# A change to a kernel

A Trainium2 kernel in Tile. Each change is traced through the code before it is run; then its result is given, and at the end why.

## The inputs

From the reference program:

~~~python
kernel_name = 'mk_conv_attn_hybrid_d2_conv_nchw128_f0d9c6'
~~~

The reference program's inputs, by name, type and shape:

~~~text
x: float32 [4, 128, 64, 64]
L0_conv_Wq: float32 [64, 128]
L0_conv_sq: float32 [64]
L0_conv_bq: float32 [64]
L0_conv_Wk: float32 [64, 128]
L0_conv_sk: float32 [64]
L0_conv_bk: float32 [64]
L0_conv_Wvg: float32 [256, 128]
L0_conv_svg: float32 [256]
L0_conv_bvg: float32 [256]
L0_conv_Wp: float32 [128, 128]
L0_conv_sp: float32 [128]
L0_conv_bp: float32 [128]
L1_attn_W: float32 [128, 128]
L1_attn_b: float32 [128]
L1_ffn_W: float32 [128, 128]
L1_ffn_V: float32 [128, 128]
L1_ffn_gamma: float32 [128]
L1_ffn_beta: float32 [128]
~~~

## The kernel

This version passes the check below. Parts that the changes do not touch are left out, as marked.

~~~python
from collections import deque
from contextlib import ExitStack
from functools import partial
import concourse.bass as bass
import concourse.tile as tile
from concourse import mybir
from concourse.masks import make_identity
from concourse._compat import with_exitstack
F32 = mybir.dt.float32
I32 = mybir.dt.int32
AF = mybir.ActivationFunctionType
ALU = mybir.AluOpType
AX = mybir.AxisListType
PSUM = bass.MemoryType.PSUM
DRAM = bass.MemoryType.DRAM
P = 128
B, C, N = 4, 128, 4096
DQ = 64
SCALE = DQ ** -0.5
GROUP = 4
NT = N // P
EPS_GN, EPS_LN, EPS_BN = 1e-5, 1e-5, 1e-5
QB = 512
NB = N // QB
NQ = QB // P
PAIRS = NT // 2
LAG = 2
SHIFT = 48.0
L, W = 32, 10
G = N // L
GB = QB // L
DEN_LO, DEN_HI = 2.0**-60, 2.0**100
TOL = 2.0**-18
SQ, BQ, SK, BK, SG, BG, GAMMA, BETA = range(8)
# ... lines 35 to 43 left out
):
# ... lines 45 to 47 left out
    const = ctx.enter_context(tc.tile_pool(name="const", bufs=1))
    dram = ctx.enter_context(tc.tile_pool(name="dram", bufs=1, space=DRAM))
    wxs_d = dram.tile([B, P, L // 2, G, 2], F32, name="wxs_d")
    t_d = dram.tile([B, NB, P, 4, NQ, 32], F32, name="t_d")
    turn_d = [dram.tile([P, QB], F32, name=f"turn{i}_d") for i in range(8)]
    t2_d = dram.tile([B, C, N], F32, name="t2_d")
    wx_d = dram.tile([B, C, N], F32, name="wx_d")
    w = const.tile([P, 8 * P], F32, name="w")
    w_q, w_k, w_v, w_g, w_p, w_a, w_f, v_t = (w[:, bass.ts(i, P)] for i in range(8))
    par = const.tile([P, 8], F32, name="par")
    bpc = const.tile([P, 1], F32, name="bpc")
    bc = const.tile([P, 4, P], F32, name="bc")
    def load():
        nc.sync.dma_start(w, wts)
        nc.sync.dma_start(par, cols)
        for i in (0, 1):
            nc.sync.dma_start(bc[:, i, :], rows[i, :].partition_broadcast(P))
        nc.sync.dma_start(bpc, rows[3:4, :].rearrange("a p -> p a"))
        for i in (2, 3):
            nc.sync.dma_start(bc[:, i, :], rows[i, :].partition_broadcast(P))
    def col(i):
        return par[:, i : i + 1]
    ident = const.tile([P, P], F32, name="ident")
    make_identity(nc, ident)
    gavg = const.tile([P, P], F32, name="gavg")
# ... lines 73 to 82 left out
    quart = const.tile([P, P], F32, name="quart")
# ... lines 84 to 94 left out
    own = const.tile([P, 4], F32, name="own")
    nc.vector.tensor_reduce(own, ident.rearrange("p (a i) -> p a i", a=4), AX.X, ALU.add)
    mhalf = const.tile([P, NQ], F32, name="mhalf")
    nc.gpsimd.memset(mhalf, -0.5)
    ones = const.tile([P, 1], F32, name="ones")
    nc.gpsimd.memset(ones, 1.0)
    shift = const.tile([P, 1], F32, name="shift")
    nc.gpsimd.memset(shift, -SHIFT)
    w_vs, w_ps = w_v, w_p
    par2 = const.tile([P, 2], F32, name="par2")
    def scales():
        nc.vector.tensor_mul(w_v, w_v, bc[:, 0, :])
        nc.vector.tensor_mul(w_p, w_p, bc[:, 2, :])
        nc.vector.tensor_scalar(par2, par[:, SG : BG + 1], 0.5, None, ALU.mult)
    def shifts():
        nc.vector.tensor_scalar(bpc, bpc, -1.0, None, ALU.add)
    def inv_sqrt(dst, var, eps):
        n = dst.shape[1]
        nc.gpsimd.tensor_scalar(dst, var, eps, None, ALU.add)
        nc.gpsimd.tensor_tensor(dst, dst, mhalf[:, :n], ALU.pow)
    par_ok = const.tile([P, 4], F32, name="par_ok")
    fast(
# ... lines 117 to 121 left out
    with ExitStack() as st:
        ps = st.enter_context(tc.tile_pool(name="ps_f", bufs=1, space=PSUM))
        bad = const.tile([1, 1], I32, name="bad")
        n_ok = ps.tile([1, 1], F32, tag="f", name="n_ok")
# ... lines 126 to 134 left out
class Work:
    def __init__(self):
        self.now = 0
        self.chains = []
    def __len__(self):
        return len(self.chains)
    def add(self, tasks, behind=1, alone=False, first=False):
        before = [c for c in self.chains if not c["alone"]]
        chain = dict(
            tasks=deque(tasks), ready=self.now + tasks[0][0], count=0, behind=behind, alone=alone,
            before=before[-1] if before and not alone and not first else None,
        )
        self.chains.insert(0 if first else len(self.chains), chain)
    def may(self, c):
        b = c["before"]
        if c["ready"] > self.now:
            return False
        if b is None or not b["tasks"]:
            return True
        return c["behind"] is not None and b["count"] > c["count"] + c["behind"]
    def step(self, c):
        task = c["tasks"].popleft()[1]
        c["count"] += 1
        if c["tasks"]:
            c["ready"] = self.now + c["tasks"][0][0]
        else:
            self.chains.remove(c)
        task()
    def run(self):
        for c in self.chains:
            if self.may(c):
                self.step(c)
                return True
        return False
    def force(self):
        self.step(self.chains[0])
# ... lines 171 to 173 left out
):
    nc = tc.nc
    keep_ctx = ExitStack()
    keep = keep_ctx.enter_context(tc.tile_pool(name="keep", bufs=1))
    bn_st = keep.tile([P, B * NB, 6], F32, name="bn_st")
    den_all = keep.tile([P, 2 * B * NT], F32, name="den_all")
    mv = keep.tile([P, 2], F32, name="bn_mv")
    gain = keep.tile([P, 1], F32, name="gain")
    bias = keep.tile([P, 1], F32, name="bias")
    first_y = keep.tile([P, 1], F32, name="first_y")
    half = keep.tile([P, 1], F32, name="half")
    nc.gpsimd.memset(half, 0.5)
    first_bias = keep.tile([P, 1], F32, name="first_bias")
    with ExitStack() as st:
        big = st.enter_context(tc.tile_pool(name="big", bufs=1))
        ep = st.enter_context(tc.tile_pool(name="ep", bufs=4))
        accp = st.enter_context(tc.tile_pool(name="accp", bufs=1))
        work = st.enter_context(tc.tile_pool(name="work", bufs=1))
        stat = st.enter_context(tc.tile_pool(name="stat", bufs=4))
        ps_o = keep_ctx.enter_context(tc.tile_pool(name="ps_o", bufs=3, space=PSUM))
        ps_m = keep_ctx.enter_context(tc.tile_pool(name="ps_m", bufs=1, space=PSUM))
        scores_ctx = ExitStack()
        ps_s = scores_ctx.enter_context(tc.tile_pool(name="ps_s", bufs=2, space=PSUM))
        ahead: deque = deque()
        pending = Work()
        def nothing():
            if ahead:
                ahead.popleft()()
        done = set()
        def flush(until=None):
            while pending and until not in done:
                pending.force()
        def attention(score_mm, bias, scale, weigh, finish, need):
            fifo: deque = deque()
            o = None
            def pop():
                nonlocal o
                n, p, e, acc = fifo.popleft()
                if p == 0:
                    o = None
                o = weigh(o, n, p, e)
                if p == PAIRS - 1:
                    finish(n, o, acc)
            for n in range(NB):
                acc = first = None
                for p in range(PAIRS):
                    need(n, p)
                    ps = ps_s.tile([P, 2, QB], F32, tag="s", name="ps")
# ... lines 222 to 224 left out
                    e = ep.tile([P, 2, QB], F32, tag="e", name="e")
# ... lines 226 to 228 left out
                    elif p == 1:
                        acc = accp.tile([P, 2, QB], F32, tag="acc", name="acc", bufs=2)
                        nc.vector.tensor_tensor(acc, first, e, ALU.add)
                    else:
                        nc.vector.tensor_tensor(acc, acc, e, ALU.add)
                    fifo.append((n, p, e, acc))
                    if len(fifo) > LAG:
                        pop()
                        if p == 0:
                            pop()
                    if ahead:
                        ahead.popleft()()
                    else:
                        pending.run()
                    pending.now += 1
            while fifo:
                pop()
        def halves(lhsT, rhs):
            cols = rhs.shape[-1]
            m = ps_s.tile([P, 2, QB], F32, tag="s", name="m2")
            for r in range(2):
                rs = bass.ts(r, DQ)
                nc.tensor.matmul(m[:, r, :cols], lhsT=lhsT[rs], rhs=rhs[rs], start=True, stop=True)
            return m[:, 0, :cols], m[:, 1, :cols]
        def turn_out(blocks, dst):
            d = work.tile([P, 4, NQ, 32], F32, tag="d", name="d", bufs=2)
            turned = nc.vector.transpose(d.rearrange("q a j i -> q j a i"), blocks)
            if n_moves == 1:
                tc.keep_in_program_order(turned)
            for f in range(4):
                nc.sync.dma_start(
                    dst.rearrange("(a i) m -> i a m", a=4)[:, :, bass.ts(f, P)],
                    d[bass.ts(f, 32)].rearrange("i a j k -> i a (j k)"),
                )
        def move(blocks, dst):
            nonlocal n_moves
            via = turn_d[n_moves % len(turn_d)]
            n_moves += 1
            turn_out(blocks, via)
            nc.sync.dma_start(dst, via)
        n_moves = 0
        def layernorm(src, dst):
            mv = stat.tile([P, NQ, 2], F32, tag="mv", name="mv")
            rstd = stat.tile([P, NQ], F32, tag="rstd", name="rstd")
            sums: deque = deque()
            for j in range(NQ):
                s6 = stat.tile([P, 6], F32, tag="s6", name="s6")
                nc.vector.bn_stats(s6, src[j])
                sums.append((mv[:, j, :], s6))
                if j > 0:
                    nc.vector.bn_aggr(*sums.popleft())
            nc.vector.bn_aggr(*sums.popleft())
            inv_sqrt(rstd, mv[:, :, 1], EPS_LN)
            for j in range(NQ):
                nc.vector.tensor_scalar(
                    dst[j], src[j], mv[:, j, 0:1], rstd[:, j : j + 1],
                    ALU.subtract, ALU.mult,
                )
        def tiles(t):
            return [t[:, :, j, :] for j in range(NQ)]
        def flat(t):
            return t.rearrange("q p j i -> q (p j i)")
        def quarters(t):
            return [t[:, j, :].rearrange("q (p i) -> q p i", p=4) for j in range(NQ)]
        def both(first, second):
            def run():
                first()
                second()
            return run
        def prepare(b, bank):
            nxt = keep.tile([P, 4 * N], F32, tag="next", name="nxt")
            xg, q = nxt[:, :N], nxt[:, N : 2 * N]
            v = nxt[:, 2 * N : 3 * N].rearrange("p (t c) -> p t c", c=P)
            k = nxt[:, 3 * N : 3 * N + N // 2]
            mv = stat.tile([P, 2], F32, tag="gmv", name="gmv", bufs=2)
            dev = stat.tile([P, 3], F32, tag="gdev", name="gdev", bufs=2)
            s6 = stat.tile([P, 8, 6], F32, tag="gs6", name="gs6", bufs=1)
# ... lines 306 to 308 left out
            def stats(i):
                for j in range(2 * i, 2 * i + 2):
                    nc.vector.bn_stats(s6[:, j, :], xg[:, bass.ts(j, 512)])
            def mean():
                nc.vector.bn_aggr(mv, s6.rearrange("p a b -> p (a b)"))
                m = ps_m.tile([P, 1], F32, tag="m", name="gm")
                nc.tensor.matmul(m, lhsT=gavg, rhs=mv[:, 0:1], start=True, stop=True)
                nc.vector.tensor_copy(dev[:, 0:1], m)
                nc.vector.tensor_sub(dev[:, 1:2], mv[:, 0:1], dev[:, 0:1])
                nc.vector.scalar_tensor_tensor(
                    dev[:, 1:2], dev[:, 1:2], dev[:, 1:2], mv[:, 1:2], ALU.mult, ALU.add
                )
            def variance():
                m = ps_m.tile([P, 1], F32, tag="m", name="gv")
                nc.tensor.matmul(m, lhsT=gavg, rhs=dev[:, 1:2], start=True, stop=True)
                nc.vector.tensor_copy(dev[:, 2:3], m)
                inv_sqrt(dev[:, 2:3], dev[:, 2:3], EPS_GN)
            def normalise(i):
                xs = xg[:, bass.ts(i, N // 8)]
                normed = nc.vector.tensor_scalar(
                    xs, xs, dev[:, 0:1], dev[:, 2:3], ALU.subtract, ALU.mult
                )
                if b == 0 and i % 4 > 0:
                    tc.keep_in_program_order(normed)
            def product(ch, m):
                nc.tensor.matmul(m, lhsT=wt["qk"], rhs=xg[:, bass.ts(ch, 512)], start=True, stop=True)
            lo, hi = slice(0, DQ), slice(DQ, P)
            def queries_of(ch, m):
                cs = bass.ts(ch, 512)
                nc.vector.tensor_scalar(
                    q[lo, cs], m[lo, :], par[lo, SQ : SQ + 1], par[lo, BQ : BQ + 1],
                    ALU.mult, ALU.add,
                )
                nc.scalar.activation(
                    q[hi, cs], m[lo, :], AF.Identity, bias=par[lo, BQ : BQ + 1],
                    scale=par[lo, SQ : SQ + 1],
                )
            def keys_of(ch, m, at=slice(0, 512)):
                ks = k[lo if ch < 4 else hi, bass.ts(ch % 4, 512)]
                nc.vector.tensor_scalar(
                    ks[:, at], m[hi, at], par[hi, SK : SK + 1], par[hi, BK : BK + 1],
                    ALU.mult, ALU.add,
                )
            def queries_keys(ch):
                m = bank(False)
                product(ch, m)
                queries_of(ch, m)
                keys_of(ch, m)
# ... lines 357 to 375 left out
            def values(ch):
# ... lines 377 to 387 left out
                nc.scalar.activation(vc, vc, AF.Tanh, scale=0.5)
                nc.vector.tensor_scalar(vc, vc, 0.5, 0.5, ALU.mult, ALU.add)
            def gate(ch):
                cs = bass.ts(ch, 512)
                m = bank(ch % 2 == 0)
                nc.tensor.matmul(m, lhsT=wt["g"], rhs=xg[:, cs], start=True, stop=True)
                nc.scalar.activation(
                    xg[:, cs], m, AF.Tanh, bias=par2[:, 1:2], scale=par2[:, 0:1]
                )
                nc.vector.tensor_scalar(xg[:, cs], xg[:, cs], 0.5, 0.5, ALU.mult, ALU.add)
            norm = [partial(stats, i) for i in range(4)] + [mean, variance]
            chunks = []
            for i in range(4):
                pair = (i, i + 4)
                chunks.append(
                    [partial(normalise, c) for c in pair] + [partial(queries_keys, c) for c in pair]
                    + [partial(values, c) for c in pair]
# ... lines 405 to 411 left out
        def layer0(b, gate, q, k, v, need):
            h = big.tile([P, NT, C], F32, tag="h", name="h")
            qt = big.tile([P, N], F32, tag="qt", name="qt")
            def score_mm(n, p, half):
                r = bass.ts(half, DQ)
                return k[r, bass.ts(p, P)], q[r, bass.ts(n, QB)]
            def weigh(o, n, p, e):
                if o is None:
                    o = [ps_o.tile([P, QB], F32, tag="o", name=f"o{r}") for r in range(2)]
                for h in range(2):
                    for r in range(2):
                        rs = bass.ts(r, DQ)
                        nc.tensor.matmul(
                            o[r], lhsT=v[rs, p + h * PAIRS, :], rhs=e[rs, h, :],
                            start=(p == 0 and h == 0), stop=(p == PAIRS - 1 and h == 1),
                        )
                return o
            def finish(n, o, acc):
                cs, ts = bass.ts(n, QB), bass.ts(n, NQ)
                og = work.tile([P, QB], F32, tag="og", name="og")
                nc.scalar.copy(og, o[1])
                nc.vector.tensor_tensor(og, o[0], og, ALU.add)
                nc.vector.tensor_tensor(og, og, gate[:, cs], ALU.mult)
                rinv = stat.tile([P, NQ], F32, tag="rinv", name="rinv")
                xb = work.tile([P, QB], F32, tag="xb", name="xb")
                t = work.tile([P, 4, NQ, 32], F32, tag="t", name="t", bufs=2)
                yt = work.tile([P, 4, NQ, 32], F32, tag="h2", name="yt")
# ... lines 439 to 442 left out
                sub = stat.tile([P, 4, NQ], F32, tag="sub", name="sub", bufs=2)
                def sums():
                    half, blocks = acc[:, 0, :], acc[:, 1, :]
                    nc.vector.tensor_tensor(half, half, blocks, ALU.add)
                    nc.vector.transpose(blocks, half)
                    nc.vector.tensor_reduce(
                        sub, blocks.rearrange("q (f j k) -> q f j k", j=NQ, f=4), AX.X, ALU.add
                    )
                    move(xb.rearrange("c (f j k) -> c j f k", j=NQ, f=4), flat(t))
                def denominators():
                    m0, m1 = halves(quart, sub.rearrange("q f j -> q (f j)"))
                    tot = stat.tile([P, 4, NQ], F32, tag="tot", name="tot", bufs=2)
# ... lines 455 to 457 left out
                    nc.vector.tensor_tensor(
                        tot, tot,
                        own.rearrange("q (f j) -> q f j", j=1).to_broadcast([P, 4, NQ]), ALU.mult,
                    )
                    den = den_all[:, b * NT + n * NQ : b * NT + (n + 1) * NQ]
                    nc.vector.tensor_reduce(den, tot.rearrange("q f j -> q j f"), AX.X, ALU.add)
                    nc.vector.reciprocal(rinv, den)
                def projection():
                    m0, m1 = halves(wt["ps"], og)
                    nc.scalar.copy(og, m1)
                    nc.vector.tensor_tensor(og, m0, og, ALU.add)
                    move(og.rearrange("c (f j k) -> c j f k", j=NQ, f=4), flat(yt))
                def tokens():
                    for j in range(NQ):
                        nc.vector.scalar_tensor_tensor(
                            t[:, :, j, :], yt[:, :, j, :], rinv[:, j : j + 1], t[:, :, j, :],
                            ALU.mult, ALU.add,
                        )
                    nc.sync.dma_start(t_d[b, n], t)
                    layernorm(tiles(t), quarters(h[:, ts, :]))
                    move(h[:, ts, :].rearrange("q j (p i) -> q j p i", p=4), qt[:, cs])
                    hn = h[:, ts, :].rearrange("q j c -> q (j c)")
                    nc.gpsimd.tensor_scalar(hn, hn, 1.0, None, ALU.add)
                    done.add((b, n))
                pending.add([(0, sums), (4, denominators), (2, projection), (4, tokens)], behind=None)
            attention(score_mm, None, SCALE, weigh, finish, need)
            return h, qt
        def layer1(b, h, qt):
            oacc = big.tile([P, NB, QB], F32, tag="oacc", name="oacc")
            dd = big.tile([P, 2, NQ * QB], F32, tag="dd", name="dd")
            tt = big.tile([P, 3, NQ * QB], F32, tag="tt", name="tt")
            fifo: deque = deque()
            own_turned: deque = deque()
            unsent: deque = deque()
            turned: deque = deque()
            clock = 0
            n_turned = 0
            parts = [0] * NB
            begun = set()
            def queries(n):
                cs = bass.ts(n, QB)
                m = ps_m.tile([P, QB], F32, tag="m", name="mq")
                moved = qt[:, cs].rearrange("c (p j k) -> c j p k", j=NQ, p=4)
                nc.tensor.matmul(m, lhsT=wt["a"], rhs=moved, start=True, stop=True)
                nc.scalar.copy(qt[:, cs], m)
# ... lines 503 to 520 left out
            def order(n):
                return [0, 1] if b == B - 1 and n == 0 else list(range(n, -1, -1))
            def turns(n, a):
                return a < n and not (b == B - 1 and n == 1)
            def upper(n, a):
                return a == n > 0
            STEPS = [[slice(0, 512), slice(512, 896)], [slice(0, 256), slice(256, 384)]]
            def columns(n, a, i, half, e):
                if upper(n, a):
                    j = 2 * i + half
                    return slice(j * P, QB), e.rearrange("p a b -> p (a b)")[:, STEPS[i][half]]
                return slice(0, QB), e[:, half, :]
            def packed(d, n, a):
                if upper(n, a):
                    return d[:, : 4 * 6 * 32].rearrange("q (f s j) -> q f s j", f=4, s=6)
                return d.rearrange("q (f b k j) -> q f b k j", f=4, b=NQ, k=NQ)
            def turn_tiles(n, a, i, e, d):
                if upper(n, a):
                    flat_e = e.rearrange("p a b -> p (a b)")
                    for at, s in (
                        ((slice(128, 256), slice(0, 1)), (slice(256, 512), slice(1, 4, 2)),
                         (slice(640, 896), slice(2, 5, 2)))
                        if i == 0 else ((slice(128, 256), slice(5, 6)),)
                    ):
                        nc.vector.transpose(
# ... lines 546 to 554 left out
            def send(n, a, d, t, queue, fs):
                size = (6 if upper(n, a) else 16) * 32
                for p in range(4):
                    for f in fs:
                        queue.dma_start(
                            t[bass.ts(f, 32), bass.ts(p, size)], d[bass.ts(p, 32), bass.ts(f, size)]
                        )
            def own_products():
                _, n, t, o = own_turned.popleft()
                assert any(f[0] == n for f in fifo)
                t = t[:, : 4 * 6 * 32].rearrange("q (p s k) -> q p s k", p=4, s=6)
                for j, s in ((3, 3), (2, 1), (1, 0)):
                    nc.tensor.matmul(
                        o[:, : j * P], lhsT=h[:, NQ * n + j, :],
                        rhs=t[:, :, s : s + j, :].rearrange("q p k j -> q k p j"),
                        start=False, stop=False,
                    )
            def direct():
                n, a, i, e, o = fifo.popleft()
                for half in range(2):
                    cols, es = columns(n, a, i, half, e)
                    nc.tensor.matmul(
                        o[:, cols], lhsT=h[:, NQ * a + 2 * i + half, :], rhs=es,
                        start=(a == order(n)[0] and i == 0 and half == 0),
                        stop=(a == order(n)[-1] and i == 1 and half == 1),
                    )
                if a == order(n)[-1] and i == 1:
                    part(n, o)
            def reversed_products():
                _, n, a, t = turned.popleft()
                ot = ps_o.tile([P, QB], F32, tag="o", name="ot")
                for j in range(NQ):
                    nc.tensor.matmul(
                        ot, lhsT=h[:, NQ * n + j, :],
                        rhs=t.rearrange("q (p b k j) -> q b k p j", p=4, b=NQ, k=NQ)[:, j],
                        start=(j == 0), stop=(j == NQ - 1),
                    )
                part(a, ot)
            def part(n, o):
                if n in begun:
                    nc.vector.tensor_tensor(oacc[:, n, :], oacc[:, n, :], o, ALU.add)
                else:
                    nc.vector.tensor_copy(oacc[:, n, :], o)
                begun.add(n)
                parts[n] += 1
                if parts[n] == NB - n - (b == B - 1 and n == 0):
                    finish(n)
            def finish_moved(n):
                cs = bass.ts(n, QB)
                rinv = stat.tile([P, NQ], F32, tag="rinv", name="rinv")
                t = ot = th = None
                def sums():
                    nonlocal t, ot
                    t = work.tile([P, 4, NQ, 32], F32, tag="t", name="t1", bufs=2)
                    nc.sync.dma_start(t, t_d[b, n])
                    ot = work.tile([P, 4, NQ, 32], F32, tag="og", name="otk")
                    move(oacc[:, n, :].rearrange("c (j f k) -> c j f k", j=NQ, f=4), flat(ot))
                def tokens():
                    nonlocal th
                    reciprocals(n, ot.rearrange("q p j i -> q j p i"), AX.XY, rinv)
                    for j in range(NQ):
                        nc.vector.scalar_tensor_tensor(
                            t[:, :, j, :], ot[:, :, j, :], rinv[:, j : j + 1], t[:, :, j, :],
                            ALU.mult, ALU.add,
                        )
                    h2 = work.tile([P, 4, NQ, 32], F32, tag="h2", name="h2m")
                    layernorm(tiles(t), tiles(h2))
                    th = work.tile([P, QB], F32, tag="th", name="thm")
                    move(h2.rearrange("q p j i -> q j p i"), th)
                    turn_out(t.rearrange("q p j i -> q j p i"), t2_d[b, :, cs])
                def inputs():
                    recurrence_inputs(n, th, ps_m.tile([P, QB], F32, tag="m", name="mw"))
                pending.add([(0, sums), (8, tokens), (8, inputs)])
            def reciprocals(n, o, axes, rinv):
                at = (B + b) * NT + n * NQ
                den = den_all[:, at : at + NQ]
                nc.vector.tensor_reduce(den, o, axes, ALU.add)
                nc.vector.tensor_scalar(den, den, 1.0 / C, None, ALU.mult)
                nc.vector.reciprocal(rinv, den)
            def recurrence_inputs(n, th, m):
                nc.tensor.matmul(m, lhsT=wt["f"], rhs=th, start=True, stop=True)
                nc.vector.bn_stats(bn_st[:, b * NB + n, :], m)
                m = m.rearrange("p (g i s) -> p i g s", i=L // 2, s=2)
                if b == B - 1 and n == 0:
                    last_inputs.append(m)
                elif b == B - 1:
                    nc.vector.tensor_copy(wxs[:, :, b, bass.ts(n, GB), :], m)
                else:
                    wx = work.tile([P, L // 2, GB, 2], F32, tag="wx", name="wx")
                    nc.vector.tensor_copy(wx, m)
                    nc.sync.dma_start(wxs_d[b, :, :, bass.ts(n, GB), :], wx)
            def finish(n):
# ... lines 647 to 649 left out
                rinv = stat.tile([P, NQ], F32, tag="rinv", name="rinv")
                t = work.tile([P, 4, NQ, 32], F32, tag="t", name="t1", bufs=2)
                if b == B - 1 and n == 0:
                    one, two = (ep.tile([P, 2, QB], F32, tag="e", name="last") for _ in range(2))
                    h2, t1 = (one[:, r, :].rearrange("q (j c) -> q j c", j=NQ) for r in range(2))
                    th = two[:, 0, :]
                    def bank():
                        return ps_o.tile([P, QB], F32, tag="o", name="ml")
                else:
                    h2 = work.tile([P, NQ, C], F32, tag="h2", name="h2")
                    th = work.tile([P, QB], F32, tag="th", name="th")
                    t1 = work.tile([P, NQ, C], F32, tag="og", name="t1b")
                    def bank():
                        return ps_m.tile([P, QB], F32, tag="m", name="m1")
                nc.sync.dma_start(t, t_d[b, n])
                def tokens():
                    m = bank().rearrange("q (j c) -> q j c", j=NQ)
                    for j in range(NQ):
                        nc.tensor.transpose(m[:, j, :], oacc[:, n, bass.ts(j, P)], ident)
                    if b == B - 1 and n == 0:
                        take_banks()
                    reciprocals(n, m, AX.X, rinv)
                    for j in range(NQ):
                        nc.vector.scalar_tensor_tensor(
                            t1[:, j, :].rearrange("q (p i) -> q p i", p=4),
                            m[:, j, :].rearrange("q (p i) -> q p i", p=4), rinv[:, j : j + 1],
                            t[:, :, j, :], ALU.mult, ALU.add,
                        )
                    layernorm(quarters(t1), quarters(h2))
                def result():
                    turn_out(t1.rearrange("q j (p i) -> q j p i", p=4), t2_d[b, :, cs])
                def turn():
                    m = bank()
                    for j in range(NQ):
                        nc.tensor.transpose(m[:, bass.ts(j, P)], h2[:, j, :], ident)
                    nc.scalar.copy(
                        th.rearrange("c (p j k) -> c j p k", j=NQ, p=4),
                        m.rearrange("c (j p k) -> c j p k", j=NQ, p=4),
                    )
                    result()
                def inputs():
                    recurrence_inputs(n, th, bank())
                if b == B - 1 and n == 0:
                    pending.add([(0, tokens)], first=True)
                    pending.add([(0, turn), (0, inputs)])
                elif b == B - 1 and n == 1:
                    pending.add([(0, tokens), (4, turn), (2, inputs)])
                elif b == B - 1 and n < 4:
                    pending.add([(0, tokens), (2, turn), (2, inputs)])
                else:
                    pending.add([(0, tokens), (8, turn), (2, inputs)])
            for n in [NB - 2, NB - 1] + list(range(NB - 3, -1, -1)):
                o = None
# ... lines 703 to 705 left out
                for a in order(n):
# ... lines 707 to 710 left out
                    for i in range(2):
                        ps = ps_s.tile([P, 2, QB], F32, tag="s", name="ps")
                        e = ep.tile([P, 2, QB], F32, tag="e", name="e")
                        if a == n == 0 and i == 1:
                            quarter(n, ps, e, before)
                        else:
                            width = 0
                            for half in range(2):
# ... lines 719 to 735 left out
                        if o is None:
                            o = ps_o.tile([P, QB], F32, tag="o", name="o")
                        if n == NB - 2 and i == 0 and a > 0:
                            queries(a - 1)
                        elif n == NB - 2 and a == 0 and i == 1:
                            flush((b, NB - 1))
                            queries(NB - 1)
                        fifo.append((n, a, i, e, o))
                        clock += 1
                        if own_turned and own_turned[0][0] <= clock:
                            own_products()
                        if len(fifo) > LAG:
                            direct()
                            if a == order(n)[0] and i == 0:
                                direct()
                        if turned and turned[0][0] <= clock:
                            reversed_products()
                        if not pending.run():
                            nothing()
                        pending.now += 2
                    if turns(n, a) or upper(n, a):
                        own = 3 if upper(n, a) else 2
                        send(n, a, d, t, nc.sync, range(own))
                        for f in range(own, NQ):
                            unsent.append(partial(send, n, a, d, t, nc.scalar, (f,)))
                    if upper(n, a):
                        own_turned.append((clock + 3, n, t, o))
                    elif turns(n, a):
                        turned.append((clock + 4, n, a, t))
            while unsent:
                unsent.popleft()()
            while fifo:
                direct()
            if b == B - 1:
                ordered.enter_context(tc.manual_schedule())
            for _ in turned:
                pending.add([(0, reversed_products)], alone=True)
        HB = B // 2
        banks = [[None] * 3 for _ in range(2)]
        last_inputs = []
        ordered = ExitStack()
        def mark(m, cols):
            nc.tensor.matmul(
                m[:, :cols], lhsT=ident, rhs=bc.rearrange("p a c -> p (a c)")[:, :cols],
                start=True, stop=True, skip_group_check=True,
            )
        def take_banks():
            scores_ctx.close()
            ps_r = keep_ctx.enter_context(tc.tile_pool(name="ps_r", bufs=1, space=PSUM))
            for i in (1, 2):
                for r in range(2):
                    banks[r][i] = ps_r.tile([P, QB], F32, tag=f"r{r}{i}", name="ps_r")
            banks[0][0] = ps_o.tile([P, QB], F32, tag="o", name="ps_r")
            banks[1][0] = ps_m.tile([P, QB], F32, tag="m", name="ps_r")
            for r in range(2):
                for i in range(3):
                    mark(banks[r][i], HB * G)
            busy(4)
        def busy(times):
            for _ in range(times):
                mark(banks[0][0], QB)
        def own_bank(_):
            return ps_m.tile([P, 512], F32, tag="m", name="mp")
        def first_bank(spare):
            return ps_o.tile([P, QB], F32, tag="o", name="po") if spare else own_bank(spare)
        parts0, norm, chunks, gates = prepare(0, first_bank)
        load()
        def warm(cols):
            m = ps_o.tile([P, QB], F32, tag="o", name="warm")
            nc.tensor.matmul(
                m[:, :cols], lhsT=ident, rhs=parts0[0][:, 1536 : 1536 + cols], start=True, stop=True
            )
# ... lines 808 to 823 left out
        def need(n, p):
            if n == 0:
                while p // 4 > 0 and n_ahead - len(ahead) < 4 * (p // 4):
                    ahead.popleft()()
        for b in range(B):
# ... lines 829 to 834 left out
            else:
                wxs = keep.tile([P, L // 2, B, G, 2], F32, tag="next", name="wxs")
# ... lines 837 to 850 left out
        nc.scalar.activation(first_y, shift, AF.Sigmoid)
        nc.vector.bn_aggr(mv, bn_st.rearrange("p a b -> p (a b)"))
        inv_sqrt(gain, mv[:, 1:2], EPS_BN)
        nc.vector.tensor_copy(wxs[:, :, B - 1, :GB, :], last_inputs[0])
        nc.vector.tensor_add(first_bias, of_half, col(BETA))
        nc.vector.tensor_mul(gain, gain, col(GAMMA))
        nc.vector.tensor_mul(bias, mv[:, 0:1], gain)
        nc.vector.tensor_sub(first_bias, first_bias, bias)
        nc.vector.tensor_sub(bias, col(BETA), bias)
    with ExitStack() as st:
        scan = st.enter_context(tc.tile_pool(name="scan", bufs=1))
        t2 = scan.tile([P, B, N], F32, name="t2s")
        for b in range(B):
            nc.sync.dma_start(t2[:, b, :], t2_d[b])
        y = scan.tile([P, L // 2, B, G, 2], F32, name="y")
        state = scan.tile([P, B, G + 1], F32, name="state")
# ... lines 867 to 869 left out
        def bank(k, s):
            return banks[s][k % 3][:, : HB * G].rearrange("p (b g) -> p b g", g=G)
        def at(tile_, i, bs):
            return tile_[:, i // 2, bs, :, i % 2]
        def preload(k):
            if k < len(steps):
                for s, bs in enumerate(halves):
                    nc.vector.tensor_scalar(bank(k, s), at(wxs, steps[k], bs), gain, None, ALU.mult)
        todo: deque = deque()
        preload(1)
        preload(2)
        for k, i in enumerate(steps):
            if k == 1:
                ordered.close()
            for s, bs in enumerate(halves):
                dst = state[:, bs, 1:] if k == W - 1 else at(y, i, bs)
                if k == 0:
                    nc.scalar.activation(dst, at(wxs, i, bs), AF.Sigmoid, bias=first_bias, scale=gain)
                    continue
                before = state[:, bs, :G] if k == W else at(y, i - 1, bs)
                nc.tensor.matmul(
                    bank(k, s), lhsT=wt["vt"], rhs=before, start=False, stop=True,
                    skip_group_check=True,
                )
                nc.scalar.activation(dst, bank(k, s), AF.Sigmoid, bias=bias)
            if k > 0:
                preload(k + 2)
            if k >= W:
                todo.extend((i - 3, b) for b in range(B) if i % 4 == 3)
                for j in range(len(todo) if i == L - 1 else min(1, len(todo))):
                    i0, b = todo.popleft()
                    to = t2[:, b, :].rearrange("p (g i s) -> p g i s", i=L // 2, s=2)
# ... lines 902 to 908 left out
        ok = scan.tile([P, 2, 2 * B * NT], F32, name="ok")
# ... lines 910 to 913 left out
        gap = scan.tile([P, B, G - 1], F32, name="gap")
# ... lines 915 to 920 left out
def general(tc, x, out, t2_d, wx_d, weights, col, par, bc, ident, gavg, inv_sqrt):
    nc = tc.nc
    w_q, w_k, w_vs, w_g, w_ps, w_a, w_f, v_t = weights
    QB = 256
    NQ = QB // P
    NB = N // QB
    KC = 1024
    NC = N // KC
    CS = 256
    LS = 128
    ctx = ExitStack()
    keep = ctx.enter_context(tc.tile_pool(name="gkeep", bufs=1))
    bn_st = keep.tile([P, B * NB, 6], F32, name="gbn_st")
    with ExitStack() as st:
        big = st.enter_context(tc.tile_pool(name="g_big", bufs=1))
        pp = st.enter_context(tc.tile_pool(name="g_pp", bufs=14))
        ptp = st.enter_context(tc.tile_pool(name="g_ptp", bufs=3))
        work = st.enter_context(tc.tile_pool(name="g_work", bufs=2))
        stat = st.enter_context(tc.tile_pool(name="g_stat", bufs=8))
        ps_s = st.enter_context(tc.tile_pool(name="g_ps_s", bufs=2, space=PSUM))
        ps_t = st.enter_context(tc.tile_pool(name="g_ps_t", bufs=2, space=PSUM))
        ps_o = st.enter_context(tc.tile_pool(name="g_ps_o", bufs=1, space=PSUM))
        ps_m = st.enter_context(tc.tile_pool(name="g_ps_m", bufs=1, space=PSUM))
        pending: deque = deque()
        def pop():
            if pending:
                pending.popleft()()
        def flush():
            while pending:
                pop()
        def attention(score_mm, scale, v, key_tile, finish):
            def scores(n, s):
                mx = stat.tile([P, NC], F32, tag="mx", name="mx")
                ls = stat.tile([P, NC], F32, tag="ls", name="ls")
                chunks = []
                for c in range(NC):
                    ps = ps_s.tile([P, 2, 512], F32, tag="s", name="ps")
# ... lines 958 to 960 left out
                    p = pp.tile([P, KC], F32, tag="p", name="p")
                    nc.vector.tensor_scalar(
                        p, ps.rearrange("p a b -> p (a b)"), scale, None, ALU.mult, ALU.max,
                        accum_out=mx[:, c : c + 1],
                    )
                    chunks.append(p)
                    pop()
                nmax = stat.tile([P, 1], F32, tag="nmax", name="nmax")
# ... lines 969 to 973 left out
                rinv = stat.tile([P, 1], F32, tag="rinv", name="rinv")
# ... lines 975 to 977 left out
            def weigh(o, probs, s, alone):
                pairs = [(c, j) for c in (2 * s, 2 * s + 1) for j in range(0, KC // P, 2)]
                ready: deque = deque()
                def products():
                    c, j, pt = ready.popleft()
                    for i in range(2):
                        nc.tensor.matmul(
                            o, lhsT=v[:, key_tile(c, j + i), :], rhs=pt[:, i, :],
                            start=(c == 0 and j + i == 0),
                            stop=(c == NC - 1 and j + i == KC // P - 1),
                        )
                for m, (c, j) in enumerate(pairs):
                    tp = ps_t.tile([P, 2, QB], F32, tag="t", name="tp")
# ... lines 991 to 995 left out
                    pt = ptp.tile([P, 2, QB], F32, tag="pt", name="pt")
                    if m % 2:
                        nc.scalar.copy(pt, tp)
                    else:
                        nc.vector.tensor_copy(pt, tp)
                    ready.append((c, j, pt))
                    if len(ready) > 1:
                        products()
# ... lines 1004 to 1008 left out
            for n in range(NB + 1):
                now = []
                for s in range(NQ):
                    if n < NB:
                        now.append(scores(n, s))
                    if before is not None:
                        if s == 0:
                            o = ps_o.tile([P, QB], F32, tag="o", name="o")
# ... lines 1017 to 1020 left out
        def layernorm(src, dst):
            mv = stat.tile([P, NQ, 2], F32, tag="mv", name="mv")
            rstd = stat.tile([P, NQ], F32, tag="rstd", name="rstd")
            for j in range(NQ):
                s6 = stat.tile([P, 6], F32, tag="s6", name="s6")
                nc.vector.bn_stats(s6, src[:, j, :])
                nc.vector.bn_aggr(mv[:, j, :], s6)
            inv_sqrt(rstd, mv[:, :, 1], EPS_LN)
            for j in range(NQ):
                nc.vector.tensor_scalar(
                    dst[:, j, :], src[:, j, :], mv[:, j, 0:1], rstd[:, j : j + 1],
                    ALU.subtract, ALU.mult,
                )
        def group_norm(b):
            xb = big.tile([P, N], F32, tag="x", name="xb")
            for i in range(2):
                nc.sync.dma_start(xb[:, bass.ts(i, N // 2)], x[b, :, bass.ts(i, N // 2)])
            xg = big.tile([P, N], F32, tag="xg", name="xg")
            mv = stat.tile([P, 2], F32, tag="gmv", name="gmv")
            dev = stat.tile([P, 3], F32, tag="gdev", name="gdev")
            def stats():
                s6 = stat.tile([P, 8, 6], F32, tag="gs6", name="gs6", bufs=1)
                for i in range(8):
                    nc.vector.bn_stats(s6[:, i, :], xb[:, bass.ts(i, 512)])
                nc.vector.bn_aggr(mv, s6.rearrange("p a b -> p (a b)"))
            def mean():
                m = ps_m.tile([P, 1], F32, tag="m", name="gm")
                nc.tensor.matmul(m, lhsT=gavg, rhs=mv[:, 0:1], start=True, stop=True)
                nc.vector.tensor_copy(dev[:, 0:1], m)
                nc.vector.tensor_sub(dev[:, 1:2], mv[:, 0:1], dev[:, 0:1])
                nc.vector.scalar_tensor_tensor(
                    dev[:, 1:2], dev[:, 1:2], dev[:, 1:2], mv[:, 1:2], ALU.mult, ALU.add
                )
            def normalise():
                m = ps_m.tile([P, 1], F32, tag="m", name="gv")
                nc.tensor.matmul(m, lhsT=gavg, rhs=dev[:, 1:2], start=True, stop=True)
                nc.vector.tensor_copy(dev[:, 2:3], m)
                inv_sqrt(dev[:, 2:3], dev[:, 2:3], EPS_GN)
                nc.vector.tensor_scalar(
                    xg, xb, dev[:, 0:1], dev[:, 2:3], ALU.subtract, ALU.mult
                )
            return xb, xg, [stats, mean, normalise]
        def project(xg):
            q = big.tile([P, N], F32, tag="q", name="q")
            k = big.tile([P, N // 2], F32, tag="k", name="k")
            v = big.tile([P, NT, P], F32, tag="v", name="v")
            for ch in range(N // 512):
                cs = bass.ts(ch, 512)
                ps = ps_s.tile([P, 2, 512], F32, tag="s", name="pqk")
                nc.tensor.matmul(ps[:, 0, :], lhsT=w_q, rhs=xg[:, cs], start=True, stop=True)
                nc.tensor.matmul(ps[:, 1, :], lhsT=w_k, rhs=xg[:, cs], start=True, stop=True)
                nc.vector.tensor_scalar(
                    q[:, cs], ps[:, 0, :], col(SQ), col(BQ), ALU.mult, ALU.add
                )
                h = slice(0, DQ) if ch < 4 else slice(DQ, P)
                nc.vector.tensor_scalar(
                    k[h, bass.ts(ch % 4, 512)], ps[h, 1, :], par[h, SK : SK + 1],
                    par[h, BK : BK + 1], ALU.mult, ALU.add,
                )
                pv = ps_s.tile([P, 2, 512], F32, tag="s", name="pvg")
# ... lines 1081 to 1097 left out
        def layer0(xb, gate, q, k, v):
            t = big.tile([P, NT, C], F32, tag="t", name="t")
            h = big.tile([P, NT, C], F32, tag="h", name="h")
            qt = big.tile([P, N], F32, tag="qt", name="qt")
            def score_mm(i, c, half):
                r = bass.ts(half, DQ)
                return q[r, bass.ts(i, P)], k[r, bass.ts(c, 512)]
            def key_tile(c, j):
                return (c + 4 * (j // 4)) * 4 + j % 4
            def finish(n, o, rinv):
                cs, ts = bass.ts(n, QB), bass.ts(n, NQ)
                og = work.tile([P, QB], F32, tag="og", name="og")
                nc.vector.tensor_tensor(og, o, gate[:, cs], ALU.mult)
                def tokens():
                    m = ps_m.tile([P, 2 * NQ, P], F32, tag="m", name="mt")
                    for j in range(NQ):
                        nc.tensor.transpose(m[:, j, :], xb[:, bass.ts(n * NQ + j, P)], ident)
                    for j in range(NQ):
                        nc.tensor.matmul(
                            m[:, NQ + j, :], lhsT=og[:, bass.ts(j, P)], rhs=w_ps,
                            start=True, stop=True,
                        )
                    nc.vector.tensor_tensor(
                        t[:, ts, :], m[:, :NQ, :], bc[:, 3:4, :].to_broadcast([P, NQ, P]), ALU.add
                    )
                    for j in range(NQ):
                        tj = t[:, n * NQ + j, :]
                        nc.vector.scalar_tensor_tensor(
                            tj, m[:, NQ + j, :], rinv[j], tj, ALU.mult, ALU.add
                        )
                    layernorm(t[:, ts, :], h[:, ts, :])
                ht = work.tile([P, QB], F32, tag="ht", name="ht")
                def turn():
                    m = ps_m.tile([P, QB], F32, tag="m", name="mh")
                    for j in range(NQ):
                        nc.tensor.transpose(m[:, bass.ts(j, P)], h[:, n * NQ + j, :], ident)
                    nc.scalar.copy(ht, m)
                def queries():
                    m = ps_m.tile([P, QB], F32, tag="m", name="mq")
                    nc.tensor.matmul(m, lhsT=w_a, rhs=ht, start=True, stop=True)
                    nc.vector.tensor_copy(qt[:, cs], m)
                pending.extend([tokens, turn, queries])
            attention(score_mm, SCALE, v, key_tile, finish)
            return t, h, qt
        def layer1(b, t, h, qt):
            def score_mm(i, c, half):
                return qt[:, bass.ts(i, P)], qt[:, bass.ts(2 * c + half, 512)]
            def key_tile(c, j):
                return c * (KC // P) + j
            def finish(n, o, rinv):
                cs, ts = bass.ts(n, QB), bass.ts(n, NQ)
                og = work.tile([P, QB], F32, tag="og", name="oa")
                nc.vector.tensor_copy(og, o)
                h2 = work.tile([P, NQ, C], F32, tag="h2", name="h2")
                th = work.tile([P, 2, QB], F32, tag="th", name="th")
                def tokens():
                    m = ps_m.tile([P, NQ, P], F32, tag="m", name="mt")
                    for j in range(NQ):
                        nc.tensor.transpose(m[:, j, :], og[:, bass.ts(j, P)], ident)
                    for j in range(NQ):
                        tj = t[:, n * NQ + j, :]
                        nc.vector.scalar_tensor_tensor(
                            tj, m[:, j, :], rinv[j], tj, ALU.mult, ALU.add
                        )
                    layernorm(t[:, ts, :], h2)
                def turn():
                    m = ps_m.tile([P, 2, QB], F32, tag="m", name="mh")
                    for j in range(NQ):
                        nc.tensor.transpose(m[:, 0, bass.ts(j, P)], t[:, n * NQ + j, :], ident)
                        nc.tensor.transpose(m[:, 1, bass.ts(j, P)], h2[:, j, :], ident)
                    nc.scalar.copy(th, m)
                    nc.sync.dma_start(t2_d[b, :, cs], th[:, 0, :])
                def inputs():
                    m = ps_m.tile([P, QB], F32, tag="m", name="mw")
                    nc.tensor.matmul(m, lhsT=w_f, rhs=th[:, 1, :], start=True, stop=True)
                    wx = work.tile([P, QB], F32, tag="wx", name="wx")
                    nc.vector.tensor_copy(wx, m)
                    nc.vector.bn_stats(bn_st[:, b * NB + n, :], wx)
                    nc.sync.dma_start(wx_d[b, :, cs], wx)
                pending.extend([tokens, turn, inputs])
            attention(score_mm, 1.0, h, key_tile, finish)
        xb, xg, steps = group_norm(0)
# ... lines 1180 to 1190 left out
    scan = ctx.enter_context(tc.tile_pool(name="g_scan", bufs=2))
    ps_r = ctx.enter_context(tc.tile_pool(name="g_ps_r", bufs=2, space=PSUM))
    mv = keep.tile([P, 2], F32, name="gbn_mv")
    nc.vector.bn_aggr(mv, bn_st.rearrange("p a b -> p (a b)"))
    gain = keep.tile([P, 1], F32, name="ggain")
# ... lines 1196 to 1198 left out
    for ck in range(N // CS):
        cs = bass.ts(ck, CS)
        wx = scan.tile([P, B, CS], F32, tag="wx", name="wxc")
        nc.sync.dma_start(wx, wx_d[:, :, cs].rearrange("b h n -> h b n"))
        t2 = scan.tile([P, B, CS], F32, tag="t2", name="t2c")
        nc.sync.dma_start(t2, t2_d[:, :, cs].rearrange("b h n -> h b n"))
        wn = scan.tile([P, CS, B], F32, tag="wn", name="wn")
# ... lines 1206 to 1209 left out
        y = scan.tile([P, CS, B], F32, tag="y", name="y")
        for part in range(CS // LS):
            ps = ps_r.tile([P, LS, B], F32, tag="r", name="ps_r")
# ... lines 1213 to 1227 left out
def kernel(**inputs):
# ... lines 1229 to 1256 left out
    for name, a in given.items():
        a = _np.ascontiguousarray(a)
        arrays[f"in_{name}_dram"] = a
        args.append(nc.dram_tensor(f"in_{name}_dram", a.shape, _mybir.dt.from_np(a.dtype), kind="ExternalInput").ap())
    args.append(nc.dram_tensor("out_0_dram", (B, C, N), F32, kind="ExternalOutput").ap())
# ... lines 1262 to 1266 left out
~~~

## The check

Each version is built for the chip and then run in the instruction-level simulator with its race detector on. The run must end, and the outputs must be finite and agree with the reference within bounds. A version can fail by a data race, a semaphore race, a deadlock, NaN or inf, wrong values, a read of memory that it has not written, or a refusal by the build. The simulator fills memory that was never written with NaN and refuses most reads of bytes that still belong to an earlier tile. Tile gives a tile its slot at its first write; tiles of one tag take their slots in the order in which the code first writes them, while other ready work may be reordered; a deadlock over slots is found when the kernel is built.

## Change 1, to the kernel above

~~~diff
--- before.py
+++ after.py
@@ -268,6 +268,8 @@
             nc.sync.dma_start(dst, via)
         n_moves = 0
         def layernorm(src, dst):
+            statistics(src)(dst)
+        def statistics(src):
             mv = stat.tile([P, NQ, 2], F32, tag="mv", name="mv")
             rstd = stat.tile([P, NQ], F32, tag="rstd", name="rstd")
             sums: deque = deque()
@@ -279,11 +281,13 @@
                     nc.vector.bn_aggr(*sums.popleft())
             nc.vector.bn_aggr(*sums.popleft())
             inv_sqrt(rstd, mv[:, :, 1], EPS_LN)
-            for j in range(NQ):
-                nc.vector.tensor_scalar(
-                    dst[j], src[j], mv[:, j, 0:1], rstd[:, j : j + 1],
-                    ALU.subtract, ALU.mult,
-                )
+            def scaled(dst):
+                for j in range(NQ):
+                    nc.vector.tensor_scalar(
+                        dst[j], src[j], mv[:, j, 0:1], rstd[:, j : j + 1],
+                        ALU.subtract, ALU.mult,
+                    )
+            return scaled
         def tiles(t):
             return [t[:, :, j, :] for j in range(NQ)]
         def flat(t):
@@ -602,29 +606,32 @@
             def finish_moved(n):
                 cs = bass.ts(n, QB)
                 rinv = stat.tile([P, NQ], F32, tag="rinv", name="rinv")
-                t = ot = th = None
+                t = ot = th = scaled = None
                 def sums():
                     nonlocal t, ot
                     t = work.tile([P, 4, NQ, 32], F32, tag="t", name="t1", bufs=2)
                     nc.sync.dma_start(t, t_d[b, n])
-                    ot = work.tile([P, 4, NQ, 32], F32, tag="og", name="otk")
+                    ot = work.tile([P, 4, NQ, 32], F32, tag="otk", name="otk", bufs=1)
                     move(oacc[:, n, :].rearrange("c (j f k) -> c j f k", j=NQ, f=4), flat(ot))
                 def tokens():
-                    nonlocal th
+                    nonlocal scaled
                     reciprocals(n, ot.rearrange("q p j i -> q j p i"), AX.XY, rinv)
                     for j in range(NQ):
                         nc.vector.scalar_tensor_tensor(
                             t[:, :, j, :], ot[:, :, j, :], rinv[:, j : j + 1], t[:, :, j, :],
                             ALU.mult, ALU.add,
                         )
+                    scaled = statistics(tiles(t))
+                def normalised():
+                    nonlocal th
                     h2 = work.tile([P, 4, NQ, 32], F32, tag="h2", name="h2m")
-                    layernorm(tiles(t), tiles(h2))
+                    scaled(tiles(h2))
                     th = work.tile([P, QB], F32, tag="th", name="thm")
                     move(h2.rearrange("q p j i -> q j p i"), th)
                     turn_out(t.rearrange("q p j i -> q j p i"), t2_d[b, :, cs])
                 def inputs():
                     recurrence_inputs(n, th, ps_m.tile([P, QB], F32, tag="m", name="mw"))
-                pending.add([(0, sums), (8, tokens), (8, inputs)])
+                pending.add([(0, sums), (10, tokens), (2, normalised), (6, inputs)])
             def reciprocals(n, o, axes, rinv):
                 at = (B + b) * NT + n * NQ
                 den = den_all[:, at : at + NQ]
@@ -759,7 +766,7 @@
                         for f in range(own, NQ):
                             unsent.append(partial(send, n, a, d, t, nc.scalar, (f,)))
                     if upper(n, a):
-                        own_turned.append((clock + 3, n, t, o))
+                        own_turned.append((clock + (4 if n > 1 else 3), n, t, o))
                     elif turns(n, a):
                         turned.append((clock + 4, n, a, t))
             while unsent:
~~~

### Trace

1. Hunks in order.
 - `layernorm` becomes `statistics(src)(dst)`. It touches stat tags `mv`, `rstd`, `s6`.
 - The scaling loop becomes a returned closure `scaled(dst)`.
 - `finish_moved`: `ot` moves from work tag `og` to a new tag `otk`, bufs=1, [P,4,4,32] F32, 2048 bytes per partition.
 - `tokens` is split into `tokens` and `normalised`. Delays go from (0,8,8) to (0,10,2,6), so three tasks become four.
 - `own_turned` time becomes `clock + 4` for n > 1 and stays `clock + 3` for n = 1.

2. The closure. `layernorm` callers get the same instructions in the same order. `scaled` is assigned in `tokens` through `nonlocal scaled` and read in `normalised`, a later task of the same chain. The `mv` and `rstd` tiles must outlive the gap. A follower's `tokens` (count 1) needs `b["count"] > 2`, so the predecessor's `normalised` has run; with bufs=4 this closes.

3. Tiles `t` and `otk`. Chain n+1's `sums` needs count > 1 in chain n, so it follows `tokens(n)`, the last reader of `ot(n)`. `t` has two slots, and `sums(n+2)` follows `tokens(n+1)`, which follows `normalised(n)`, the last reader of `t(n)`. Both are in order.

4. Space, since 2048 bytes are added.
 - big is 3·16384 + 16384 + 24576 = 90112. ep is 16384, acc 8192, work 18432 + 2048 = 20480.
 - const plus keep is bounded by the scan phase: t2 65536, y 65536, state 2064, ok 2048, gap 2032 come to 137216, which leaves at most about 75,600 of about 212,800.
 - The first phase is then at most about 210,800, plus about 1100 for the small stat tiles: near 211,900 of about 212,800. The printed tiles fit; tiles on unseen lines cannot be added.

5. `own_products` at clock+4. Row n starts after clock s and its upper block ends at s+2, so the time is s+6. For n = 2 the row has 6 steps, and s+6 is its last; `fifo` holds n, and the `stop` product is issued later. The assertion holds. For n = 1 nothing changed. No fault here.

6. Does the longer chain still drain before the next batch's layer 0 needs its slots? Rows run 6, 7, 5, 4, 3, 2, 1, 0 with 14, 16, 12, 10, 8, 6, 4, 2 steps, so they end at clocks 14, 30, 42, 52, 60, 66, 70, 72. `now` at step c is 2c−2. A row's own last product is taken at the next row's first step, where two `direct()` calls run. The routing at the top of `finish` is unseen; `finish_moved` is taken to serve the batches before the last, since the special cases printed below it concern the last.
 - Chain 4 is added at 53: sums 53, tokens 58, normalised 59, inputs 62.
 - Chain 3 is added at 61: sums 61, tokens 66, normalised 67, inputs 70.
 - Chain 2 is added at 67 and runs sums at 68; tokens are ready at now=144, after the layer's last step.
 - Chain 1 is added at 71 and is blocked, because chain 2 has count 1.
 - Block (1,0) has its reversal time at 70+4 = 74, beyond 72, so it goes into an `alone` chain. Only it completes row 0.

7. Layer 0 of the next batch, one tick per pair, tick 0 at now=144, with `ahead` taken as empty (a non-empty one only delays):
 - 0: chain 2 tokens. 1: chain 1 sums. 2: chain 2 normalised. 3: the reversed products, which add chain 0. 8: chain 2 inputs.
 - 11: chain 1 tokens. 12: chain 0 sums. 13: chain 1 normalised. 19: chain 1 inputs.
 - 22: chain 0 tokens. 24: normalised. 30: inputs.

 Layer 0's `finish(0)` comes at tick 16 (n=1, p=0, two pops). It writes `og(0)` at once through `nc.scalar.copy(og, o[1])` and adds a chain with `behind=None`, which waits until chain 0 has no tasks. That gives sums at 31, denominators at 35, projection at 37. `finish(1)` comes at tick 32 and writes `og(1)`.

8. Same count on the old delays, to test the method. Chain 2: sums 67, tokens 71. Chain 1: sums 72. Reversal at tick 0; chain 1 tokens at 6; chain 0 sums 7, tokens 15, inputs 23. Layer 0's sums 24, denominators 28, projection 30. That precedes tick 32, so the old order is sound, with two ticks to spare. The new order exceeds it by five.

9. Is a late projection merely slow, since ready work may be reordered? `og` has bufs=1 in `work`, so `og(1)` needs `og(0)` released, after its last use in `projection(0)` (matmul read, `nc.scalar.copy(og, m1)`, the add and the move).
 - `projection(0)` calls `halves`, which takes a tile of `ps_s` tag `s`, bufs=2, written in tag order after the scores of ticks 36 and 37. It takes the slot of score 36, which must first be read into `e` 36.
 - `e` has four slots; `e` 36 takes that of `e` 32, released by `weigh(2, 0)`.
 - `weigh(2, 0)` needs two `ps_o` tiles with bufs=3. The two `o` tiles of n=1 stay held until `finish(1)` reads them, so only one slot is free, and the r=1 product cannot start.
 - `finish(1)`'s first read of `o[1]` is the copy into `og(1)`, which waits for `projection(0)`.

 The chain closes: og(1) → projection(0) → score slot 36 → e slot 32 → o slot → finish(1) → og(1). No reordering breaks it, because each link is a slot taken in tag order. Giving `ot` its own tag removes the `ot`/`og` clash, but not `og(0)`/`og(1)`.

10. What could stop it: a `flush()` on the left-out lines around the batch loop. The leftover reversal is handed to `pending` as an `alone` chain at the end of `layer1`, which points to carrying tasks over, yet those lines are not visible.

11. Weighing. Values, tile lifetimes inside the chain and the assertion appear sound; space is tight. The fault expected first is a slot cycle over `og`, found when the kernel is built, because the previous batch's last chain should now drain at tick 30 instead of 23.

Verdict before the run: it deadlocks (chance of passing: 22 in 100).

### Result

The version deadlocked.

~~~text
DeadlockException: Deadlock detected!
Tile nxt_6148 (needed by I-6152, InstDMACopy from kernel.py::312) is waiting for a slot of tag 'next' of pool 'keep' (bufs=1); all of that tag's slots are held by nxt_2166.
Tile xb_4917 (needed by I-4920, InstDMACopy from kernel.py::443) is waiting for a slot of tag 'xb' (without tag= or offset=, a tile's tag is its name) of pool 'work' (bufs=1); all of that tag's slots are held by xb_4671.
Tile og_4666 (needed by I-4667, InstTensorCopy from kernel.py::436) is waiting for a slot of tag 'og' (without tag= or offset=, a tile's tag is its name) of pool 'work' (bufs=1); all of that tag's slots are held by og_4429.
Tile o1_4691 (needed by I-4693, InstMatmult from kernel.py::428) is waiting for a slot of tag 'o' of pool 'ps_o' (bufs=3); all of that tag's slots are held by o0_4453, o0_4690, o1_4454.
Tile e_4718 (needed by I-4719, InstActivation from kernel.py::226) is waiting for a slot of tag 'e' (without tag= or offset=, a tile's tag is its name) of pool 'ep' (bufs=4); all of that tag's slots are held by e_4656, e_4680, e_4687, e_4699.
Tile m2_4735 (needed by I-4736, InstMatmult from kernel.py::251) is waiting for a slot of tag 's' of pool 'ps_s' (bufs=2); all of that tag's slots are held by ps_4715, ps_4725.
If the tiles on a line above must be live at the same time, raise bufs= for their tag or give some of them another tag.
  line 1269, in kernel: with _tile.TileContext(nc) as tc:
~~~

## Trying a fix

Steps 7 and 9 found it: `og_4666` waits for `og_4429`, `m2_4735` for `ps_4715`, `e_4718` for `e_4656`, and `o1_4691` for the two older `o` tiles. The ten-tick delay before `tokens` pushes `projection` to tick 37. A repair must bring it to tick 36 or earlier.

~~~diff
--- before.py
+++ after.py
@@ -632,5 +632,5 @@
                 def inputs():
                     recurrence_inputs(n, th, ps_m.tile([P, QB], F32, tag="m", name="mw"))
-                pending.add([(0, sums), (10, tokens), (2, normalised), (6, inputs)])
+                pending.add([(0, sums), (8, tokens), (2, normalised), (6, inputs)])
             def reciprocals(n, o, axes, rinv):
                 at = (B + b) * NT + n * NQ
~~~

Chain 2's `tokens` now run at the layer's last step. Chain 1 runs `sums` at tick 1 and `tokens` at 9; chain 0 runs `sums` at 10, `tokens` at 18 and `inputs` at 26. Layer 0's first chain follows at 27, 31 and 33, so `projection` has three ticks in hand. The split, the `otk` tile and the later own products stay. The risks are `ahead` work on left-out lines that uses up the slack, and the tight space total. Chance of passing: 80 in 100.

The patched version passed the check.

The run confirms that the shorter delay opens the ring in the build; the patched version was not run on a chip. It cures the fault by order and adds no wait. It gives up the wider gap before `tokens`, back to the original eight, and keeps the split, `otk` and the later own products. Tick 33 assumes that `ahead` is empty, which the left-out lines decide. Tick 36 as the limit is counted, not run. An earlier tick is also not the only possible repair: a second slot for `og` would remove the link from `og(1)` to `projection(0)`, if the space allows it; that was not run.

## Why change 1 failed

The rule comes from `Work.may`: layer 0's chain has `behind=None`, so its `sums` wait until layer 1's last chain is empty, and every delay in `finish_moved` counts against block 0's `projection`, the last reader of the single `og`. Before the change nothing enforced the order; the delays 8 and 8 alone put that reader at tick 30, ahead of the tick at which the ring closes.

On a chip. The build stops while the instructions are being ordered, so no program exists and nothing reaches a chip.

The trace in hindsight. Step 9 decided it, and the message prints its ring; the four held `e` tiles and two `ps` tiles fit ticks 32 to 35 and 36, 37. Step 8 measures against the wrong limit: "with two ticks to spare". The patched version's projection falls at 33 by the same count, after tick 32, and passes. By step 9's own chain 37 is the first tick that closes, so the old 30 had six ticks to spare before 36. Steps 6 and 7 rested on left-out lines: the routing in `finish` and an empty `ahead`. The result settles step 10's doubt: no flush broke the ring.

To carry over. When a change lengthens the delays of a task chain that later work must wait behind, recount the tick of the last reader of each tile whose slot a later tile of its tag must take, and follow the slots that reader's own scratch tile needs, to see whether they lead back to that tile's next writer.
